# A change to a kernel

A Trainium2 kernel in raw Bass. Each change is traced through the code before it is run; then its result is given, and at the end why.

## The inputs

From the reference program:

~~~python
kernel_name = 'mk_lm_tower_d1_tok_ids1024_r4_aff61f'
~~~

The reference program's inputs, by name, type and shape:

~~~text
x: int32 [4, 1024]
L0_tok_weights: float32 [1026, 256]
L0_attn_w_attn: float32 [768, 256]
L0_attn_w_proj: float32 [256, 256]
L0_ffn_w1: float32 [1024, 256]
L0_ffn_b1: float32 [1024]
L0_ffn_w2: float32 [256, 1024]
L0_ffn_b2: float32 [256]
~~~

## The kernel

This version passes the check below. Parts that the changes do not touch are left out, as marked.

~~~python
from contextlib import ExitStack
import concourse.bass as bass
from concourse import mybir
ALU = mybir.AluOpType
ACT = mybir.ActivationFunctionType
AX = mybir.AxisListType
BF16 = mybir.dt.bfloat16
F32 = mybir.dt.float32
I32 = mybir.dt.int32
U32 = mybir.dt.uint32
P = 128
PAD_IDX = 1.0
SEP_ID = 4.0
HEADS = 16
SLOT = 32
RG = P // SLOT
LN_EPS = 1e-5
QMAX = 127.0
MIN_RANGE = 1e-6
MIN_MEAN = 1e-8
ROUND = 12582912.0
MASKED = -1e30
NO_CAP = 1e9
def lm_tower_kernel(nc, tokens, table, w_attn, w_proj, w1, b1, w2, b2, out):
    B, T = tokens.shape
    C = table.shape[1]
    D = C // HEADS
    DV = D + 1
    HID = w1.shape[0]
    NT = T // P
    KC = C // P
    HC = HID // P
    G4 = HEADS // RG
    HALF = P // 4 // 2
    RLAST = P - SLOT
    TAIL = T - P
    assert (P, KC, G4, RG, B) == (128, 2, 4, 4, 4)
    with ExitStack() as ctx:
        def sb(name, shape, dt):
            return ctx.enter_context(nc.sbuf_tensor(name, shape, dt))
        def sem(name):
            return ctx.enter_context(nc.semaphore(name))
        h = sb("h", [P, B, NT, C], F32)
        zqT = sb("zqT", [P, KC, B * T], BF16)
        w1T = sb("w1T", [P, KC, HID], BF16)
        w2T = sb("w2T", [P, HC, C], BF16)
        gq = sb("gq", [P, 2, HC, 512], BF16)
        identf = sb("identf", [P, P], F32)
        identb = sb("identb", [P, P], BF16)
        ones3 = sb("ones3", [SLOT, P], BF16)
        b1T = sb("b1T", [P, HC], F32)
        b1s = sb("b1s", [P, HC], F32)
        b2p = sb("b2p", [SLOT, C], BF16)
        sc = sb("sc", [P, 32], F32)
        gm = sb("gm", [P, B * HC], F32)
        gbuf = sb("gbuf", [P, B, HC, T], F32)
        arena = gbuf[:, :, :, :].rearrange("p b c t -> p (b c t)")
        z = arena[:, (B - 1) * HC * T:].rearrange("p (b t c) -> p b t c", b=B, t=NT)
        side = sb("side", [P, T + 384], F32)
        gqf = gq[:, :, :, :].rearrange("p i c n -> p (i c n)").bitcast(F32)
        zqf = zqT[:, :, :].rearrange("p k n -> p (k n)").bitcast(F32)
        areas = {"arena": arena[:, :(B - 1) * HC * T], "z": arena[:, (B - 1) * HC * T:], "side": side[:, :],
                 "gq": gqf, "zqT": zqf}
        top = {n: 0 for n in areas}
        def carve(words, dt=F32, area="arena"):
            a = areas[area][:, top[area]:top[area] + words]
            top[area] += words
            assert top[area] <= areas[area].shape[1], area
            return a if dt == F32 else a.bitcast(dt)
# ... lines 70 to 76 left out
        w2q = carve(KC * HID // 2, BF16).rearrange("p (o c) -> p o c", c=HID)
        wqkT = carve(KC * 2 * HEADS * SLOT).rearrange("p (k s n) -> p k s n", k=KC, s=2)
        wvT = carve(KC * C).rearrange("p (k n) -> p k n", k=KC)
        wpT = carve(KC * C).rearrange("p (k n) -> p k n", k=KC)
        w1row = carve(C)
        iota = carve(T, area="side")
        zq = gqf.bitcast(BF16).rearrange("p (b n) -> p b n", b=B)
        xf, notpad, valid, sepj = (carve(T, area="zqT")[0:B, :] for _ in range(4))
        xs, lastsep, pos = sepj.bitcast(I32), notpad, xf
        bat = carve(8)[0:B, :]
        idx = carve(B * NT, U32)
        nbi = carve(8, I32)
        xh = carve(B * C).rearrange("p (b c) -> p b c", b=B)
# ... lines 90 to 92 left out
        prob = carve(2 * HEADS * P).rearrange("p (i r g k) -> p i r g k", i=2, r=RG, g=G4)
# ... lines 94 to 109 left out
        gtab = carve(C, area="gq")
        mcount = carve(TAIL, area="gq")
        den = carve(TAIL, area="gq")
        rtab = carve(TAIL, area="gq")
        stats = carve(B * NT * 6, area="side").rearrange("p (n s) -> p n s", s=6)
        mv = carve(B * NT * 2, area="side").rearrange("p (n s) -> p n s", s=2)
        rstd = carve(B * NT)
        zm = carve(NT)
        b2f = carve(C, area="gq")[0:3, :]
        b2r = carve(C, area="gq")[0:3, :]
        b2h = carve(3 * C // 2, BF16, area="gq")[0:3, :].rearrange("p (i c) -> p i c", i=3)
        b2s = carve(2 * C)[0:3, :].rearrange("p (i c) -> p i c", i=2)
        ones = carve(P)
        wsum = carve(4)
# ... lines 124 to 137 left out
        ps = ctx.enter_context(nc.psum_tensor("ps", [P, 8, 512], F32))
        ATT_SC, ATT_INV, EXP_SC, OUT_SC = 0, 2, 4, 5
        W_MAX, W_ALL, W_SC, W_INV = 6, 8, 10, 12
        Z_MAX, Z_ALL, Z_SC, Z_INV, S1 = 14, 15, 16, 17, 18
        G_MAX, G_ALL, G_SC, G_INV, S2 = 19, 20, 21, 22, 23
        RMAGIC, MARK = 24, 25
        def col(i, n=1):
            return sc[:, i:i + n]
        s_x, s_wa, s_wp, s_row, s_w1, s_w2, s_b1, s_b2, s_fill = [
            sem(n) for n in ("s_x", "s_wa", "s_wp", "s_row", "s_w1", "s_w2", "s_b1", "s_b2", "s_fill")]
# ... lines 148 to 150 left out
        s_dch = sem("s_dch")
# ... lines 152 to 190 left out
        s_cols = sem("s_cols")
        s_bd = sem("s_bd")
        s_G = sem("s_G")
        s_Gev = sem("s_Gev")
        s_R = sem("s_R")
        s_tail = sem("s_tail")
        s_ht = sem("s_ht")
        s_mv = sem("s_mv")
        s_rstd = sem("s_rstd")
        s_zmax = sem("s_zmax")
        s_zall = sem("s_zall")
        s_s1 = sem("s_s1")
        s_zr = sem("s_zr")
        s_zq = sem("s_zq")
        s_zT = sem("s_zT")
        s_zTev = sem("s_zTev")
        s_h1 = sem("s_h1")
        s_gelu = sem("s_gelu")
        s_gred = sem("s_gred")
        s_gmax = sem("s_gmax")
        s_gall = sem("s_gall")
        s_s2 = sem("s_s2")
        s_gr = sem("s_gr")
        s_gq = sem("s_gq")
        s_o = sem("s_o")
        s_fin = sem("s_fin")
        s_out = sem("s_out")
# ... lines 218 to 226 left out
        def standing_wait(eng, s, value):
            eng.compute_val(value)
            eng.wait_ge(s_nb, 1)
            eng.wait_ge(s, value)
        def later_tiles(eng, begin, tile):
            eng.wait_ge(s_nb, 1)
            most = eng.value_load(nbi[0:1, B:B + 1], min_val=1, max_val=NT)
            with eng.If(most > 1):
                tiles, count = eng.alloc_register("tiles"), eng.alloc_register("count")
                eng.reg_mov(tiles, 0)
                eng.reg_mov(count, 0)
                begin()
                with eng.Fori(0, B) as b:
                    active = eng.value_load(nbi[0:1, bass.ds(b, 1)], min_val=1, max_val=NT)
                    with eng.Fori(1, NT) as t:
                        with eng.If(active > t):
                            n = eng.snap(tiles, min_val=0, max_val=B * NT)
                            tile(b, t, n, count)
                            eng.reg_add(tiles, tiles, 1)
                        eng.nop()
                    eng.nop()
                eng.nop()
        def key_blocks(eng, t, count, unit):
            with eng.Fori(0, t) as kb:
                unit(kb, eng.snap(count, min_val=0, max_val=B * NT * NT), False)
                eng.reg_add(count, count, 1)
            unit(t, eng.snap(count, min_val=0, max_val=B * NT * NT), True)
            eng.reg_add(count, count, 1)
        block = ctx.enter_context(nc.Block())
        @block.sync
        def _(sp):
            sp.dma_start(xs, tokens).then_inc(s_x, 16)
            sp.dma_start(b1r, b1.rearrange("(c p) -> c p", p=P)).then_inc(s_b1, 16)
            sp.dma_start(wa, w_attn.rearrange("(o p) c -> p o c", p=P)).then_inc(s_wa, 16)
            sp.dma_start(wp, w_proj.rearrange("(o p) c -> p o c", p=P)).then_inc(s_wp, 16)
            sp.dma_start(w1row, table[1:2, :].broadcast_to([P, C])).then_inc(s_row, 16)
            sp.dma_start(w1f.rearrange("p (o c) -> p o c", c=C),
                         w1.rearrange("(o p) c -> p o c", p=P)).then_inc(s_w1, 16)
            sp.dma_start(w2f.rearrange("p (o c) -> p o c", c=HID),
                         w2.rearrange("(o p) c -> p o c", p=P)).then_inc(s_w2, 16)
            sp.dma_start(b2f, b2.rearrange("(a c) -> a c", a=1).broadcast_to([3, C])).then_inc(s_b2, 16)
            sp.wait_ge(s_row, 16)
            for b in range(B):
                sp.dma_start(h[:, b, 1:, :], w1row.unsqueeze(1).broadcast_to([P, NT - 1, C])).then_inc(s_fill, 16)
            for n in range(2 * B):
                sp.wait_ge(s_fin, n + 1)
                b, t0 = n // 2, NT // 2 * (n % 2)
                sp.dma_start(out[b, t0 * P:(t0 + NT // 2) * P, :].rearrange("(t p) c -> p t c", p=P),
                             h[:, b, t0:t0 + NT // 2, :]).then_inc(s_out, 16)
            sp.wait_ge(s_out, 16 * 2 * B)
        @block.gpsimd
        def _(pool):
            chain = [0]
            def link(ins):
                chain[0] += 1
                ins.then_inc(s_pch, 1)
                pool.wait_ge(s_pch, chain[0])
            g = nc.gpsimd
            g.iota(iota, [[1, T]], base=0, channel_multiplier=0,
                   allow_small_or_imprecise_dtypes=True).then_inc(s_iota, 1)
            link(g.memset(identf[:, :], 0.0))
            g.affine_select(identf[:, :], identf[:, :], [[-1, P]], ALU.not_equal, 1.0, base=0,
                            channel_multiplier=1).then_inc(s_const, 1)
            pool.wait_ge(s_const, 1)
            g.tensor_copy(identb[:, :], identf[:, :]).then_inc(s_const, 1)
            g.memset(ones, 1.0).then_inc(s_const, 1)
            g.memset(wqkT.rearrange("p k s n -> p (k s n)"), 0.0).then_inc(s_const, 1)
# ... lines 294 to 301 left out
            link(g.memset(halves, -0.5))
            pool.wait_ge(s_idx, 1)
            for b in range(B):
                g.indirect_dma_start(h[:, b, 0, :], None, table,
# ... lines 306 to 321 left out
            g.tensor_tensor(rstd[:, 0:B], rstd[:, 0:B], halves[:, 0:B], ALU.pow).then_inc(s_rstd1, 1)
            pool.wait_ge(s_wmax, 1)
            g.partition_all_reduce(col(W_ALL, 2), col(W_MAX, 2), P, bass.bass_isa.ReduceOp.max).then_inc(s_wsc, 1)
            pool.wait_ge(s_wsc, 2)
            pool.wait_ge(s_w1, 16)
            link(g.tensor_scalar(w1f, w1f, col(W_INV), ROUND, ALU.mult, ALU.add))
            g.tensor_scalar(w1q.rearrange("p o c -> p (o c)"), w1f, -ROUND, 1.0, ALU.add,
                            ALU.mult).then_inc(s_w1q, 1)
            pool.wait_ge(s_w2, 16)
            link(g.tensor_scalar(w2f, w2f, col(W_INV + 1), ROUND, ALU.mult, ALU.add))
            g.tensor_scalar(w2q.rearrange("p o c -> p (o c)"), w2f, -ROUND, 1.0, ALU.add,
                            ALU.mult).then_inc(s_w2q, 1)
            def begin():
                pool.wait_ge(s_job, 4)
                pool.wait_ge(s_w1q, 1)
                pool.wait_ge(s_w2q, 1)
                g.memset(vals.rearrange("p t n -> p (t n)"), 1.0).then_inc(s_Bones, 1)
            def tile(b, t, n, count):
                standing_wait(pool, s_Bh, n + 1)
                g.tensor_copy(idxblk, idx[:, bass.ds(t * B + b, 1)]).then_inc(s_Bidx, 1)
                standing_wait(pool, s_Bidx, n + 1)
                g.indirect_dma_start(hblk, None, table,
                                     bass.IndirectOffsetOnAxis(ap=idxblk, axis=0)).then_inc(s_Bemb, 16)
                standing_wait(pool, s_Bmv, n + 1)
                g.tensor_scalar(brstd, bmv[:, 1:2], LN_EPS, None, ALU.add).then_inc(s_Bvar, 1)
                standing_wait(pool, s_Bvar, n + 1)
                g.tensor_tensor(brstd, brstd, halves[:, 0:1], ALU.pow).then_inc(s_Brstd, 1)
            later_tiles(pool, begin, tile)
            for t in range(NT):
                pool.wait_ge(s_mv, t + 1)
                link(g.tensor_scalar(rstd[:, B * t:B * t + B], mv[:, B * t:B * t + B, 1], LN_EPS, None, ALU.add))
                g.tensor_tensor(rstd[:, B * t:B * t + B], rstd[:, B * t:B * t + B], halves[:, 0:B],
                                ALU.pow).then_inc(s_rstd, 1)
            pool.wait_ge(s_zmax, 1)
            g.partition_all_reduce(col(Z_ALL), col(Z_MAX), P, bass.bass_isa.ReduceOp.max).then_inc(s_zall, 1)
            pool.wait_ge(s_gmax, 1)
            g.partition_all_reduce(col(G_ALL), col(G_MAX), P, bass.bass_isa.ReduceOp.max).then_inc(s_gall, 1)
        @block.scalar
        def _(act):
            a = nc.scalar
            def job(n, dst):
                act.wait_ge(s_job, n + 1)
                src = ps[:, 6 + n % 2, :].bitcast(BF16)[:, 0:512]
                if dst is wqkT:
                    src = src.rearrange("p (k h d) -> p k h d", k=KC, h=HEADS)
                    dst = wqkT[:, :, n, :].rearrange("p k (h s) -> p k h s", h=HEADS)[:, :, :, 0:D]
                else:
                    src = src.rearrange("p (k n) -> p k n", k=KC)
                a.copy(dst, src).then_inc(s_jobev, 1)
            act.wait_ge(s_const, 5)
            for n in range(2):
                job(n, wqkT)
            job(2, wvT)
            job(3, wpT)
            act.wait_ge(s_xhT, 1)
            a.copy(xhT, ps[:, 0:2, :]).then_inc(s_xhTev, 1)
            for i in range(2):
                act.wait_ge(s_v, i + 1)
                a.copy(vx[:, 2 * i:2 * i + 2, :, 0:D].rearrange("p b h d -> p (b h) d"),
                       ps[:, i, :].rearrange("p (n d) -> p n d", d=D)).then_inc(s_vev, 1)
            for n in range(1, 2 * G4, 2):
                act.wait_ge(s_qk, n + 1)
                a.copy(qkT[:, n // G4, n % G4, :], ps[:, 2 + n % 4, :]).then_inc(s_qkeva, 1)
            for b in range(B):
                act.wait_ge(s_sub, b + 1)
# ... lines 387 to 395 left out
            def tile(b, t, n, count):
                standing_wait(act, s_BxT, n + 1)
                a.copy(xblkT, ps[:, 0, 0:KC * P].rearrange("p (k n) -> p k n", k=KC)).then_inc(s_BxTe, 1)
                standing_wait(act, s_Bqkv, n + 1)
                a.copy(keys[:, 0, :].rearrange("p (g n) -> p g n", g=G4),
                       qkT[:, 1, :, bass.ds(b * P, P)]).then_inc(s_Bkv, 1)
                a.copy(vals[:, 0, :], vx[:, bass.ds(b, 1)].rearrange("p b h d -> p (b h d)")).then_inc(s_Bkv, 1)
                a.copy(qblk, ps[:, 3, :]).then_inc(s_Bkv, 1)
                a.copy(keys[:, bass.ds(t, 1), :].rearrange("p t n -> p (t n)"), ps[:, 2, :]).then_inc(s_Bkv, 1)
                a.copy(vals[:, bass.ds(t, 1), :].rearrange("p t (h d) -> p (t h) d", d=DV)[:, :, 0:D],
                       ps[:, 1, 0:C].rearrange("p (h d) -> p h d", d=D)).then_inc(s_Bkv, 1)
                standing_wait(act, s_Bkv, n * 5 + 5)
                def unit(kb, u, diagonal):
                    standing_wait(act, s_BO, u + 1)
                    a.copy(kblk, keys[:, bass.ds(kb, 1), :].rearrange("p t n -> p (t n)")).then_inc(s_Bst, 1)
                    a.copy(vblk, vals[:, bass.ds(kb, 1), :].rearrange("p t n -> p (t n)")).then_inc(s_Bst, 1)
                    standing_wait(act, s_Bsub, u + 1)
                    pb = prob[:, 0].rearrange("p r g k -> p (r g k)")
                    a.activation(pb, pb, ACT.Exp, scale=col(EXP_SC)).then_inc(s_Bexp, 1)
                    a.activation(alpha, alpha, ACT.Exp, scale=col(EXP_SC)).then_inc(s_Bexp, 1)
                key_blocks(act, t, count, unit)
                standing_wait(act, s_ByT, n + 1)
                a.copy(yblkT, ps[:, 1, 0:KC * P].rearrange("p (k n) -> p k n", k=KC)).then_inc(s_ByTe, 1)
            later_tiles(act, lambda: act.wait_ge(s_Bones, 1), tile)
            for i in range(4):
                job(4 + i, w1T[:, :, 256 * i:256 * i + 256])
            for i in range(4):
                job(8 + i, w2T[:, 2 * i:2 * i + 2, :])
            act.wait_ge(s_G, 1)
            a.copy(gtab, ps[:, 6, 0:C]).then_inc(s_Gev, 1)
            act.wait_ge(s_s1, 2)
            with act.Fori(0, B) as b:
                for c in range(HC):
                    act.wait_ge(s_h1, b * HC + (c + 1))
                    a.activation(gbuf[:, bass.ds(b, 1), c, :].rearrange("p b (u n) -> p (b u) n", u=2),
                                 ps[:, 2 * (c % 2):2 * (c % 2) + 2, :], ACT.Gelu,
                                 bias=b1s[:, c:c + 1], scale=col(S1)).then_inc(s_gelu, 1)
            act.wait_ge(s_s2, 1)
            with act.Fori(0, B) as b:
                for u in range(2):
                    gv = gbuf[:, bass.ds(b, 1), :, 512 * u:512 * u + 512].rearrange("p b c n -> p (b c) n")
                    a.activation(gv, gv, ACT.Identity, bias=col(RMAGIC), scale=col(G_INV)).then_inc(s_gr, 1)
        @block.vector
        def _(dve):
            v = nc.vector
            chain = [0]
            def link(ins):
                chain[0] += 1
                ins.then_inc(s_dch, 1)
                dve.wait_ge(s_dch, chain[0])
            def nextwait(ins):
                chain[0] += 1
                ins.then_inc(s_dch, 1)
                return chain[0]
            nextwait(v.memset(col(RMAGIC), ROUND))
            dve.wait_ge(s_x, 16)
            link(v.tensor_copy(xf, xs))
            dve.wait_ge(s_iota, 1)
            link(v.tensor_scalar(notpad, xf, PAD_IDX, None, ALU.not_equal))
            nextwait(v.tensor_tensor_scan(valid, notpad, notpad, 1.0, ALU.mult, ALU.mult))
            link(v.scalar_tensor_tensor(sepj, xf, SEP_ID, iota[0:B, :], ALU.is_equal, ALU.mult))
            link(v.tensor_tensor_scan(lastsep, sepj, sepj, 0.0, ALU.max, ALU.max))
            link(v.scalar_tensor_tensor(pos, iota[0:B, :], 1.0, lastsep, ALU.add, ALU.subtract))
            nextwait(v.tensor_tensor(pos, pos, valid, ALU.mult))
            link(v.tensor_reduce(bat[:, 0:1], valid, AX.X, ALU.add))
            link(v.tensor_scalar(bat[:, 1:2], bat[:, 0:1], 1.0 / P, -(P - 1.0) / (2 * P), ALU.mult, ALU.add))
# ... lines 462 to 513 left out
            def scores(b):
                dve.wait_ge(s_S, b + 1)
                link(v.tensor_reduce(smax[:, b], ps[:, 0:4, :].rearrange("p r (g k) -> p r g k", g=G4), AX.X,
                                     ALU.max))
                if b >= 2:
                    dve.wait_ge(s_T, RG * (b - 1))
                v.tensor_tensor(prob[:, b % 2].rearrange("p r g k -> p (r g) k"),
                                ps[:, 0:4, :].rearrange("p r (g k) -> p (r g) k", g=G4),
                                smax[:, b].rearrange("p r g -> p (r g)").unsqueeze(2).broadcast_to([P, HEADS, P]),
                                ALU.subtract).then_inc(s_sub, 1)
            def turned(b):
                for r in range(1, RG, 2):
                    dve.wait_ge(s_T, RG * b + r + 1)
                    v.tensor_copy(probT[:, r].rearrange("p g q -> p (g q)"), ps[:, 4 + r % 2, :]).then_inc(s_Tevd, 1)
# ... lines 528 to 564 left out
            def heads(x):
                return x.rearrange("p (g r d) -> p r g d", g=G4, r=RG)
            def tile(b, t, n, count):
                def done(ins):
                    ins.then_inc(s_Bd, 1)
                    dve.reg_add(dreg, dreg, 1)
                    standing_wait(dve, s_Bd, dve.snap(dreg, min_val=1, max_val=1 << 20))
# ... lines 572 to 626 left out
            def begin():
                dve.reg_mov(dreg, 0)
                dve.sem_inc(s_BOe, 1)
# ... lines 630 to 639 left out
            v.scalar_tensor_tensor(b2p[0:3, :], b2h[:, 2], identf[0:3, 2:3], b2s[:, 1], ALU.mult,
                                   ALU.add).then_inc(s_b2p, 1)
            dve.wait_ge(s_cols, 1)
            dve.wait_ge(s_poolc, 7)
# ... lines 644 to 647 left out
            dve.wait_ge(s_cols, 2)
            link(v.tensor_copy(decol, ps[:, 5, 0:2]))
            link(v.tensor_scalar(mcount, iota[:, P:T], jcol, 0.0, ALU.subtract, ALU.max))
            link(v.tensor_scalar(den, mcount, decol[:, 1:2], decol[:, 0:1], ALU.mult, ALU.add))
            link(v.reciprocal(den, den))
            v.scalar_tensor_tensor(rtab, mcount, cap, den, ALU.min, ALU.mult).then_inc(s_R, 1)
            dve.wait_ge(s_fill, 16 * B)
            def stat(t):
                for b in range(B):
                    nextwait(v.bn_stats(stats[:, B * t + b, :], h[:, b, t, :]))
                dve.wait_ge(s_dch, chain[0])
                for b in range(B):
                    ins = v.bn_aggr(mv[:, B * t + b, :], stats[:, B * t + b, :])
                    if b < B - 1:
                        nextwait(ins)
                ins.then_inc(s_mv, 1)
            def norm(t):
                dve.wait_ge(s_rstd, t + 1)
                for b in range(B):
                    n = nextwait(v.tensor_scalar(z[:, b, t, :], h[:, b, t, :], mv[:, B * t + b, 0:1],
                                                 rstd[:, B * t + b:B * t + b + 1], ALU.subtract, ALU.mult))
                dve.wait_ge(s_dch, n)
                nextwait(v.tensor_reduce(zm[:, t:t + 1], z[:, :, t, :], AX.XY, ALU.max, apply_absolute_value=True))
            dve.wait_ge(s_h2, B)
            stat(0)
            for t in range(1, NT):
                dve.wait_ge(s_tail, t)
                v.scalar_tensor_tensor(h[:, :, t, :], ps[:, 4 * (t % 2):4 * (t % 2) + 4, 0:C], col(OUT_SC),
                                       h[:, :, t, :], ALU.mult, ALU.add).then_inc(s_ht, 1)
                dve.wait_ge(s_ht, t)
                stat(t)
                norm(t - 1)
            norm(NT - 1)
            dve.wait_ge(s_dch, chain[0])
            v.tensor_reduce(col(Z_MAX), zm, AX.X, ALU.max).then_inc(s_zmax, 1)
            dve.wait_ge(s_zall, 1)
            link(v.tensor_scalar(col(Z_SC), col(Z_ALL), MIN_RANGE, 1.0 / QMAX, ALU.max, ALU.mult))
            link(v.reciprocal(col(Z_INV), col(Z_SC)))
            v.tensor_tensor(col(S1), col(Z_SC), col(W_SC), ALU.mult).then_inc(s_s1, 1)
            dve.wait_ge(s_s1, 1)
            v.tensor_scalar(b1s[:, :], b1T[:, :], col(S1), None, ALU.mult).then_inc(s_s1, 1)
            def zquant(b):
                zv = z[:, b].rearrange("p t c -> p (t c)")
                v.tensor_scalar(zv, zv, col(Z_INV), ROUND, ALU.mult, ALU.add).then_inc(s_zr, 1)
                dve.wait_ge(s_zr, b + 1)
                v.tensor_scalar(zq[:, b, :], zv, ROUND, None, ALU.subtract).then_inc(s_zq, 1)
            def zturned(b):
                for k in range(KC):
                    dve.wait_ge(s_zT, KC * b + k + 1)
                    v.tensor_copy(zqT[:, k, T * b:T * b + T], ps[:, 4 + k, :].bitcast(BF16)).then_inc(s_zTev, 1)
            zquant(0)
            for b in range(B):
                if b + 1 < B:
                    zquant(b + 1)
                zturned(b)
            with dve.Fori(0, B) as b:
                for c in range(HC):
                    dve.wait_ge(s_gelu, b * HC + (c + 1))
                    v.tensor_reduce(gm[:, bass.ds(b * HC + c, 1)],
                                    gbuf[:, bass.ds(b, 1), c, :].rearrange("p b n -> p (b n)"), AX.X, ALU.max,
                                    apply_absolute_value=True).then_inc(s_gred, 1)
            dve.wait_ge(s_gred, B * HC)
            v.tensor_reduce(col(G_MAX), gm[:, :], AX.X, ALU.max).then_inc(s_gmax, 1)
            dve.wait_ge(s_gall, 1)
            link(v.tensor_scalar(col(G_SC), col(G_ALL), MIN_RANGE, 1.0 / QMAX, ALU.max, ALU.mult))
            link(v.tensor_tensor(col(S2), col(G_SC), col(W_SC + 1), ALU.mult))
            v.reciprocal(col(G_INV), col(G_SC)).then_inc(s_s2, 1)
            def final(n, b, u):
                dve.wait_ge(s_o, n + 1)
                hv = h[:, bass.ds(b, 1), 4 * u:4 * u + 4, :].rearrange("p b (k t) c -> p (b k) (t c)", k=2)
                v.scalar_tensor_tensor(hv, ps[:, 4 * u:4 * u + 2, :], col(S2), hv, ALU.mult,
                                       ALU.add).then_inc(s_fin, 1)
            def ints(n, b, u, first):
                dve.wait_ge(s_gr, n + 1)
                if not first:
                    dve.wait_ge(s_o, n - 1)
                v.tensor_scalar(gq[:, u], gbuf[:, bass.ds(b, 1), :, 512 * u:512 * u + 512]
                                .rearrange("p b c n -> p (b c) n"), ROUND, None, ALU.subtract).then_inc(s_gq, 1)
            ints(0, 0, 0, True)
            ints(1, 0, 1, True)
            final(0, 0, 0)
            with dve.Fori(1, B) as b:
                ints(b * 2, b, 0, False)
                final(b * 2 - 1, b - 1, 1)
                ints(b * 2 + 1, b, 1, False)
                final(b * 2, b, 0)
            final(2 * B - 1, B - 1, 1)
        @block.tensor
        def _(pe):
            m = nc.tensor
            def job(n, srcs):
                if n >= 2:
                    pe.wait_ge(s_jobev, n - 1)
                bank = ps[:, 6 + n % 2, :].bitcast(BF16)
                for i, s in enumerate(srcs):
                    last = m.transpose(bank[:, P * i:P * i + P], s, identb[:, :])
                last.then_inc(s_job, 1)
# ... lines 745 to 750 left out
            m.transpose(ps[:, 4, 256:256 + HC], b1r, identf[0:HC, 0:HC])
            m.matmul(ps[0:1, 4, 128:128 + B], bat[:, 2:3], identf[0:B, 0:B], start=True, stop=True).then_inc(s_posT, 1)
            pe.wait_ge(s_wsum, 1)
            m.matmul(ps[:, 5, 0:2], ones, wsum[:, 0:2], start=True, stop=True).then_inc(s_wtot, 1)
            pe.wait_ge(s_wq, 1)
            for s in range(3):
# ... lines 757 to 801 left out
            def turn(b):
                pe.wait_ge(s_exp, b + 1)
                for r in range(RG):
                    n = RG * b + r
                    if n >= 2:
                        if n % 2:
                            pe.wait_ge(s_Tevd, (n - 2) // 2 + 1)
                        else:
                            pe.wait_ge(s_Teva, (n - 2) // 2 + 1)
                    for g in range(G4):
                        last = m.transpose(ps[:, 4 + r % 2, P * g:P * g + P], prob[:, b % 2, r, g, :], identf[:, :])
                    last.then_inc(s_T, 1)
# ... lines 814 to 923 left out
                                    bd[:, b, k].rearrange("p i h -> p (i h)"), wpT[:, k, :],
                                    start=(k == 0), stop=(k == KC - 1))
            last.then_inc(s_G, 1)
            pe.wait_ge(s_Gev, 1)
            pe.wait_ge(s_R, 1)
            pe.wait_ge(s_h2, B)
            for t in range(1, NT):
                if t >= 3:
                    pe.wait_ge(s_ht, t - 2)
                for b in range(B):
                    q = slice(SLOT * b, SLOT * b + SLOT)
                    last = m.matmul(ps[:, 4 * (t % 2) + b, 0:C], rtab[q, P * (t - 1):P * t], gtab[q, :],
                                    start=True, stop=True)
                last.then_inc(s_tail, 1)
            def zturn(b):
                pe.wait_ge(s_zq, b + 1)
                if b:
                    pe.wait_ge(s_zTev, KC * b)
                for k in range(KC):
                    for t in range(NT):
                        last = m.transpose(ps[:, 4 + k, :].bitcast(BF16)[:, P * t:P * t + P],
                                           zq[:, b, C * t + P * k:C * t + P * k + P], identb[:, :])
                    last.then_inc(s_zT, 1)
            def hidden(b, first):
                pe.wait_ge(s_zTev, KC * b + KC)
                for c in range(HC):
                    if not first or c >= 2:
                        pe.wait_ge(s_gelu, b * HC + (c - 1))
                    for k in range(KC):
                        for u in range(2):
                            last = m.matmul(ps[:, 2 * (c % 2) + u, :], w1T[:, k, P * c:P * c + P],
                                            zqT[:, k, bass.ds(b * T + 512 * u, 512)],
                                            start=(k == 0), stop=(k == KC - 1))
                    last.then_inc(s_h1, 1)
            pe.wait_ge(s_ht, NT - 1)
            zturn(0)
            for b in range(B):
                if b + 1 < B:
                    zturn(b + 1)
                hidden(b, b == 0)
            pe.wait_ge(s_b2p, 1)
            def second(n, u, first):
                pe.wait_ge(s_gq, n + 1)
                if not first:
                    pe.wait_ge(s_fin, n - 1)
                for i in range(4):
                    o = ps[:, 4 * u + i // 2, C * (i % 2):C * (i % 2) + C]
                    for c in range(HC):
                        m.matmul(o, gq[:, u, c, P * i:P * i + P], w2T[:, c, :], start=(c == 0), stop=False)
                    last = m.matmul(o, ones3[0:3, :], b2p[0:3, :], start=False, stop=True)
                last.then_inc(s_o, 1)
            pe.wait_ge(s_gelu, B * HC)
            second(0, 0, True)
            second(1, 1, True)
            with pe.Fori(1, B) as b:
                second(b * 2, 0, False)
                second(b * 2 + 1, 1, False)
_INS = ["x", "L0_tok_weights", "L0_attn_w_attn", "L0_attn_w_proj", "L0_ffn_w1", "L0_ffn_b1", "L0_ffn_w2",
        "L0_ffn_b2"]
def kernel(**inputs):
    import numpy as _np
    import concourse.bacc as _bacc
    from concourse import mybir as _mybir
    from concourse.bass_utils import run_bass_kernel_spmd as _run
    nc = _bacc.Bacc("TRN2", target_bir_lowering=False, num_devices=1)
    arrays, args = {}, []
    for name in _INS:
        a = _np.ascontiguousarray(inputs[name])
        arrays[f"in_{name}_dram"] = a
        args.append(nc.dram_tensor(f"in_{name}_dram", a.shape, _mybir.dt.from_np(a.dtype), kind="ExternalInput").ap())
    shape = (*inputs["x"].shape, inputs["L0_tok_weights"].shape[1])
    args.append(nc.dram_tensor("out_0_dram", shape, _mybir.dt.float32, kind="ExternalOutput").ap())
    lm_tower_kernel(nc, *args)
    r = _run(nc, [arrays], core_ids=[0])
    return r.results[0]["out_0_dram"]
~~~

## The check

Each version is built for the chip and then run in the instruction-level simulator with its race detector on. The run must end, and the outputs must be finite and agree with the reference within bounds. A version can fail by a data race, a semaphore race, a deadlock, NaN or inf, wrong values, a read of memory that it has not written, or a refusal by the build. The simulator fills memory that was never written with NaN and refuses most reads of bytes that still belong to an earlier tile.

## Change 1, to the kernel above

~~~diff
--- before.py
+++ after.py
@@ -34,6 +34,8 @@
     HALF = P // 4 // 2
     RLAST = P - SLOT
     TAIL = T - P
+    GT = 256
+    NG = T // GT
     assert (P, KC, G4, RG, B) == (128, 2, 4, 4, 4)
     with ExitStack() as ctx:
         def sb(name, shape, dt):
@@ -44,7 +46,7 @@
         zqT = sb("zqT", [P, KC, B * T], BF16)
         w1T = sb("w1T", [P, KC, HID], BF16)
         w2T = sb("w2T", [P, HC, C], BF16)
-        gq = sb("gq", [P, 2, HC, 512], BF16)
+        gq = sb("gq", [P, NG, HC, GT], BF16)
         identf = sb("identf", [P, P], F32)
         identb = sb("identb", [P, P], BF16)
         ones3 = sb("ones3", [SLOT, P], BF16)
@@ -55,7 +57,7 @@
         gm = sb("gm", [P, B * HC], F32)
         gbuf = sb("gbuf", [P, B, HC, T], F32)
         arena = gbuf[:, :, :, :].rearrange("p b c t -> p (b c t)")
-        z = arena[:, (B - 1) * HC * T:].rearrange("p (b t c) -> p b t c", b=B, t=NT)
+        zf = arena[:, (B - 1) * HC * T:].rearrange("p (k n) -> p k n", k=KC)
         side = sb("side", [P, T + 384], F32)
         gqf = gq[:, :, :, :].rearrange("p i c n -> p (i c n)").bitcast(F32)
         zqf = zqT[:, :, :].rearrange("p k n -> p (k n)").bitcast(F32)
@@ -80,7 +82,6 @@
         wpT = carve(KC * C).rearrange("p (k n) -> p k n", k=KC)
         w1row = carve(C)
         iota = carve(T, area="side")
-        zq = gqf.bitcast(BF16).rearrange("p (b n) -> p b n", b=B)
         xf, notpad, valid, sepj = (carve(T, area="zqT")[0:B, :] for _ in range(4))
         xs, lastsep, pos = sepj.bitcast(I32), notpad, xf
         bat = carve(8)[0:B, :]
@@ -114,6 +115,9 @@
         stats = carve(B * NT * 6, area="side").rearrange("p (n s) -> p n s", s=6)
         mv = carve(B * NT * 2, area="side").rearrange("p (n s) -> p n s", s=2)
         rstd = carve(B * NT)
+        nbias = carve(B * NT)
+        z, added = (prob[:, n].rearrange("p r g k -> p (r g k)").rearrange("p (i b c) -> p i b c", i=2, b=B)
+                    for n in range(2))
         zm = carve(NT)
         b2f = carve(C, area="gq")[0:3, :]
         b2r = carve(C, area="gq")[0:3, :]
@@ -194,16 +198,20 @@
         s_Gev = sem("s_Gev")
         s_R = sem("s_R")
         s_tail = sem("s_tail")
+        s_added = sem("s_added")
         s_ht = sem("s_ht")
         s_mv = sem("s_mv")
         s_rstd = sem("s_rstd")
         s_zmax = sem("s_zmax")
         s_zall = sem("s_zall")
         s_s1 = sem("s_s1")
+        s_nbias = sem("s_nbias")
+        s_z = sem("s_z")
+        s_zT = sem("s_zT")
+        s_zf = sem("s_zf")
         s_zr = sem("s_zr")
+        s_zq0 = sem("s_zq0")
         s_zq = sem("s_zq")
-        s_zT = sem("s_zT")
-        s_zTev = sem("s_zTev")
         s_h1 = sem("s_h1")
         s_gelu = sem("s_gelu")
         s_gred = sem("s_gred")
@@ -268,12 +276,12 @@
             sp.wait_ge(s_row, 16)
             for b in range(B):
                 sp.dma_start(h[:, b, 1:, :], w1row.unsqueeze(1).broadcast_to([P, NT - 1, C])).then_inc(s_fill, 16)
-            for n in range(2 * B):
+            for n in range(B * NG):
                 sp.wait_ge(s_fin, n + 1)
-                b, t0 = n // 2, NT // 2 * (n % 2)
-                sp.dma_start(out[b, t0 * P:(t0 + NT // 2) * P, :].rearrange("(t p) c -> p t c", p=P),
-                             h[:, b, t0:t0 + NT // 2, :]).then_inc(s_out, 16)
-            sp.wait_ge(s_out, 16 * 2 * B)
+                b, t0 = n // NG, GT // P * (n % NG)
+                sp.dma_start(out[b, t0 * P:t0 * P + GT, :].rearrange("(t p) c -> p t c", p=P),
+                             h[:, b, t0:t0 + GT // P, :]).then_inc(s_out, 16)
+            sp.wait_ge(s_out, 16 * B * NG)
         @block.gpsimd
         def _(pool):
             chain = [0]
@@ -347,13 +355,27 @@
                 standing_wait(pool, s_Bvar, n + 1)
                 g.tensor_tensor(brstd, brstd, halves[:, 0:1], ALU.pow).then_inc(s_Brstd, 1)
             later_tiles(pool, begin, tile)
-            for t in range(NT):
+            def deviation(t):
                 pool.wait_ge(s_mv, t + 1)
                 link(g.tensor_scalar(rstd[:, B * t:B * t + B], mv[:, B * t:B * t + B, 1], LN_EPS, None, ALU.add))
                 g.tensor_tensor(rstd[:, B * t:B * t + B], rstd[:, B * t:B * t + B], halves[:, 0:B],
                                 ALU.pow).then_inc(s_rstd, 1)
+            deviation(0)
+            pool.wait_ge(s_fill, 16 * B)
+            for t in range(1, NT):
+                pool.wait_ge(s_added, t)
+                g.tensor_tensor(h[:, :, t, :], h[:, :, t, :], added[:, t % 2], ALU.add).then_inc(s_ht, 1)
+                if t > 1:
+                    deviation(t - 1)
+            deviation(NT - 1)
             pool.wait_ge(s_zmax, 1)
             g.partition_all_reduce(col(Z_ALL), col(Z_MAX), P, bass.bass_isa.ReduceOp.max).then_inc(s_zall, 1)
+            pool.wait_ge(s_s1, 1)
+            for b in range(1, B):
+                link(g.tensor_scalar(zf[:, :, T * b:T * b + T], zf[:, :, T * b:T * b + T], col(Z_INV), ROUND,
+                                     ALU.mult, ALU.add))
+                g.tensor_scalar(zqT[:, :, T * b:T * b + T], zf[:, :, T * b:T * b + T], -ROUND, 1.0, ALU.add,
+                                ALU.mult).then_inc(s_zq, 1)
             pool.wait_ge(s_gmax, 1)
             g.partition_all_reduce(col(G_ALL), col(G_MAX), P, bass.bass_isa.ReduceOp.max).then_inc(s_gall, 1)
         @block.scalar
@@ -422,18 +444,49 @@
             for i in range(4):
                 job(8 + i, w2T[:, 2 * i:2 * i + 2, :])
             act.wait_ge(s_G, 1)
-            a.copy(gtab, ps[:, 6, 0:C]).then_inc(s_Gev, 1)
+            a.activation(gtab, ps[:, 6, 0:C], ACT.Identity, scale=col(OUT_SC)).then_inc(s_Gev, 1)
+            def normalise(t):
+                act.wait_ge(s_nbias, t + 1)
+                if t >= 2:
+                    act.wait_ge(s_zT, t - 1)
+                for b in range(B):
+                    n = B * t + b
+                    a.activation(z[:, t % 2, b, :], h[:, b, t, :], ACT.Identity, bias=nbias[:, n:n + 1],
+                                 scale=rstd[:, n:n + 1]).then_inc(s_z, 1)
+            def turned(t):
+                act.wait_ge(s_zT, t + 1)
+                a.copy(zf.rearrange("p k (b t n) -> p t (k b) n", b=B, t=NT)[:, t],
+                       ps[:, 4 + 2 * (t % 2):6 + 2 * (t % 2), :].rearrange("p k (b n) -> p (k b) n",
+                                                                           b=B)).then_inc(s_zf, 1)
+            def fetch(t):
+                act.wait_ge(s_tail, t)
+                if t >= 3:
+                    act.wait_ge(s_ht, t - 2)
+                a.copy(added[:, t % 2], ps[:, 0:B, C * (t % 2):C * (t % 2) + C]).then_inc(s_added, 1)
+            fetch(1)
+            fetch(2)
+            for t in range(NT):
+                normalise(t)
+                if t + 3 < NT:
+                    fetch(t + 3)
+                if t:
+                    turned(t - 1)
+            turned(NT - 1)
+            act.wait_ge(s_s1, 1)
+            for u in range(2):
+                zv = zf[:, :, 512 * u:512 * u + 512]
+                a.activation(zv, zv, ACT.Identity, bias=col(RMAGIC), scale=col(Z_INV)).then_inc(s_zr, 1)
             act.wait_ge(s_s1, 2)
-            with act.Fori(0, B) as b:
-                for c in range(HC):
-                    act.wait_ge(s_h1, b * HC + (c + 1))
-                    a.activation(gbuf[:, bass.ds(b, 1), c, :].rearrange("p b (u n) -> p (b u) n", u=2),
-                                 ps[:, 2 * (c % 2):2 * (c % 2) + 2, :], ACT.Gelu,
-                                 bias=b1s[:, c:c + 1], scale=col(S1)).then_inc(s_gelu, 1)
+            for n in range(B * HC):
+                b, c = n // HC, n % HC
+                act.wait_ge(s_h1, n + 1)
+                a.activation(gbuf[:, b, c, :].rearrange("p (u n) -> p u n", u=2),
+                             ps[:, 2 * (n % 4):2 * (n % 4) + 2, :], ACT.Gelu,
+                             bias=b1s[:, c:c + 1], scale=col(S1)).then_inc(s_gelu, 1)
             act.wait_ge(s_s2, 1)
             with act.Fori(0, B) as b:
-                for u in range(2):
-                    gv = gbuf[:, bass.ds(b, 1), :, 512 * u:512 * u + 512].rearrange("p b c n -> p (b c) n")
+                for i in range(NG):
+                    gv = gbuf[:, bass.ds(b, 1), :, GT * i:GT * i + GT].rearrange("p b c n -> p (b c) n")
                     a.activation(gv, gv, ACT.Identity, bias=col(RMAGIC), scale=col(G_INV)).then_inc(s_gr, 1)
         @block.vector
         def _(dve):
@@ -651,7 +704,6 @@
             link(v.tensor_scalar(den, mcount, decol[:, 1:2], decol[:, 0:1], ALU.mult, ALU.add))
             link(v.reciprocal(den, den))
             v.scalar_tensor_tensor(rtab, mcount, cap, den, ALU.min, ALU.mult).then_inc(s_R, 1)
-            dve.wait_ge(s_fill, 16 * B)
             def stat(t):
                 for b in range(B):
                     nextwait(v.bn_stats(stats[:, B * t + b, :], h[:, b, t, :]))
@@ -661,23 +713,26 @@
                     if b < B - 1:
                         nextwait(ins)
                 ins.then_inc(s_mv, 1)
-            def norm(t):
+            def bias(t):
                 dve.wait_ge(s_rstd, t + 1)
-                for b in range(B):
-                    n = nextwait(v.tensor_scalar(z[:, b, t, :], h[:, b, t, :], mv[:, B * t + b, 0:1],
-                                                 rstd[:, B * t + b:B * t + b + 1], ALU.subtract, ALU.mult))
-                dve.wait_ge(s_dch, n)
-                nextwait(v.tensor_reduce(zm[:, t:t + 1], z[:, :, t, :], AX.XY, ALU.max, apply_absolute_value=True))
+                dve.wait_ge(s_mv, t + 1)
+                v.scalar_tensor_tensor(nbias[:, B * t:B * t + B], mv[:, B * t:B * t + B, 0], -1.0,
+                                       rstd[:, B * t:B * t + B], ALU.mult, ALU.mult).then_inc(s_nbias, 1)
+            def largest(t):
+                dve.wait_ge(s_zf, t + 1)
+                nextwait(v.tensor_reduce(zm[:, t:t + 1], zf.rearrange("p k (b t n) -> p t (k b) n", b=B, t=NT)[:, t],
+                                         AX.XY, ALU.max, apply_absolute_value=True))
             dve.wait_ge(s_h2, B)
             stat(0)
             for t in range(1, NT):
-                dve.wait_ge(s_tail, t)
-                v.scalar_tensor_tensor(h[:, :, t, :], ps[:, 4 * (t % 2):4 * (t % 2) + 4, 0:C], col(OUT_SC),
-                                       h[:, :, t, :], ALU.mult, ALU.add).then_inc(s_ht, 1)
                 dve.wait_ge(s_ht, t)
                 stat(t)
-                norm(t - 1)
-            norm(NT - 1)
+                bias(t - 1)
+                if t >= 3:
+                    largest(t - 3)
+            bias(NT - 1)
+            for t in range(NT - 3, NT):
+                largest(t)
             dve.wait_ge(s_dch, chain[0])
             v.tensor_reduce(col(Z_MAX), zm, AX.X, ALU.max).then_inc(s_zmax, 1)
             dve.wait_ge(s_zall, 1)
@@ -686,20 +741,10 @@
             v.tensor_tensor(col(S1), col(Z_SC), col(W_SC), ALU.mult).then_inc(s_s1, 1)
             dve.wait_ge(s_s1, 1)
             v.tensor_scalar(b1s[:, :], b1T[:, :], col(S1), None, ALU.mult).then_inc(s_s1, 1)
-            def zquant(b):
-                zv = z[:, b].rearrange("p t c -> p (t c)")
-                v.tensor_scalar(zv, zv, col(Z_INV), ROUND, ALU.mult, ALU.add).then_inc(s_zr, 1)
-                dve.wait_ge(s_zr, b + 1)
-                v.tensor_scalar(zq[:, b, :], zv, ROUND, None, ALU.subtract).then_inc(s_zq, 1)
-            def zturned(b):
-                for k in range(KC):
-                    dve.wait_ge(s_zT, KC * b + k + 1)
-                    v.tensor_copy(zqT[:, k, T * b:T * b + T], ps[:, 4 + k, :].bitcast(BF16)).then_inc(s_zTev, 1)
-            zquant(0)
-            for b in range(B):
-                if b + 1 < B:
-                    zquant(b + 1)
-                zturned(b)
+            for u in range(2):
+                dve.wait_ge(s_zr, u + 1)
+                v.tensor_scalar(zqT[:, :, 512 * u:512 * u + 512], zf[:, :, 512 * u:512 * u + 512], ROUND, None,
+                                ALU.subtract).then_inc(s_zq0, 1)
             with dve.Fori(0, B) as b:
                 for c in range(HC):
                     dve.wait_ge(s_gelu, b * HC + (c + 1))
@@ -712,26 +757,29 @@
             link(v.tensor_scalar(col(G_SC), col(G_ALL), MIN_RANGE, 1.0 / QMAX, ALU.max, ALU.mult))
             link(v.tensor_tensor(col(S2), col(G_SC), col(W_SC + 1), ALU.mult))
             v.reciprocal(col(G_INV), col(G_SC)).then_inc(s_s2, 1)
-            def final(n, b, u):
+            def final(n, b, i):
                 dve.wait_ge(s_o, n + 1)
-                hv = h[:, bass.ds(b, 1), 4 * u:4 * u + 4, :].rearrange("p b (k t) c -> p (b k) (t c)", k=2)
-                v.scalar_tensor_tensor(hv, ps[:, 4 * u:4 * u + 2, :], col(S2), hv, ALU.mult,
-                                       ALU.add).then_inc(s_fin, 1)
-            def ints(n, b, u, first):
+                hv = h[:, bass.ds(b, 1), 2 * i:2 * i + 2, :].rearrange("p b t c -> p (b t c)")
+                v.scalar_tensor_tensor(hv, ps[:, i, :], col(S2), hv, ALU.mult, ALU.add).then_inc(s_fin, 1)
+            def ints(n, b, i, first):
                 dve.wait_ge(s_gr, n + 1)
                 if not first:
-                    dve.wait_ge(s_o, n - 1)
-                v.tensor_scalar(gq[:, u], gbuf[:, bass.ds(b, 1), :, 512 * u:512 * u + 512]
+                    dve.wait_ge(s_o, n - (NG - 1))
+                v.tensor_scalar(gq[:, i], gbuf[:, bass.ds(b, 1), :, GT * i:GT * i + GT]
                                 .rearrange("p b c n -> p (b c) n"), ROUND, None, ALU.subtract).then_inc(s_gq, 1)
-            ints(0, 0, 0, True)
-            ints(1, 0, 1, True)
-            final(0, 0, 0)
+            for i in range(NG):
+                ints(i, 0, i, True)
+                if i >= 2:
+                    final(i - 2, 0, i - 2)
             with dve.Fori(1, B) as b:
-                ints(b * 2, b, 0, False)
-                final(b * 2 - 1, b - 1, 1)
-                ints(b * 2 + 1, b, 1, False)
-                final(b * 2, b, 0)
-            final(2 * B - 1, B - 1, 1)
+                for i in range(NG):
+                    ints(b * NG + i, b, i, False)
+                    if i < 2:
+                        final(b * NG + i - 2, b - 1, NG + i - 2)
+                    else:
+                        final(b * NG + i - 2, b, i - 2)
+            for i in range(NG - 2, NG):
+                final((B - 1) * NG + i, B - 1, i)
         @block.tensor
         def _(pe):
             m = nc.tensor
@@ -927,57 +975,62 @@
             pe.wait_ge(s_Gev, 1)
             pe.wait_ge(s_R, 1)
             pe.wait_ge(s_h2, B)
-            for t in range(1, NT):
+            def later(t):
                 if t >= 3:
-                    pe.wait_ge(s_ht, t - 2)
+                    pe.wait_ge(s_added, t - 2)
                 for b in range(B):
                     q = slice(SLOT * b, SLOT * b + SLOT)
-                    last = m.matmul(ps[:, 4 * (t % 2) + b, 0:C], rtab[q, P * (t - 1):P * t], gtab[q, :],
-                                    start=True, stop=True)
+                    last = m.matmul(ps[:, b, C * (t % 2):C * (t % 2) + C],
+                                    rtab[q, P * (t - 1):P * t], gtab[q, :], start=True, stop=True)
                 last.then_inc(s_tail, 1)
-            def zturn(b):
-                pe.wait_ge(s_zq, b + 1)
-                if b:
-                    pe.wait_ge(s_zTev, KC * b)
-                for k in range(KC):
-                    for t in range(NT):
-                        last = m.transpose(ps[:, 4 + k, :].bitcast(BF16)[:, P * t:P * t + P],
-                                           zq[:, b, C * t + P * k:C * t + P * k + P], identb[:, :])
-                    last.then_inc(s_zT, 1)
-            def hidden(b, first):
-                pe.wait_ge(s_zTev, KC * b + KC)
+            def zturn(t):
+                pe.wait_ge(s_z, B * t + B)
+                if t >= 2:
+                    pe.wait_ge(s_zf, t - 1)
+                for k in range(KC):
+                    for b in range(B):
+                        last = m.transpose(ps[:, 4 + 2 * (t % 2) + k, P * b:P * b + P],
+                                           z[:, t % 2, b, P * k:P * k + P], identf[:, :])
+                last.then_inc(s_zT, 1)
+            for t in range(1, NT):
+                later(t)
+                if t >= 2:
+                    zturn(t - 2)
+            zturn(NT - 2)
+            zturn(NT - 1)
+            def hidden(b, c, first):
+                if not first:
+                    pe.wait_ge(s_gelu, b * HC + (c - 3))
+                for k in range(KC):
+                    for u in range(2):
+                        last = m.matmul(ps[:, 2 * (c % 4) + u, :], w1T[:, k, P * c:P * c + P],
+                                        zqT[:, k, bass.ds(b * T + 512 * u, 512)],
+                                        start=(k == 0), stop=(k == KC - 1))
+                last.then_inc(s_h1, 1)
+            pe.wait_ge(s_zq0, 2)
+            for c in range(HC):
+                hidden(0, c, c < 4)
+            with pe.Fori(1, B) as b:
+                pe.wait_ge(s_zq, b)
                 for c in range(HC):
-                    if not first or c >= 2:
-                        pe.wait_ge(s_gelu, b * HC + (c - 1))
-                    for k in range(KC):
-                        for u in range(2):
-                            last = m.matmul(ps[:, 2 * (c % 2) + u, :], w1T[:, k, P * c:P * c + P],
-                                            zqT[:, k, bass.ds(b * T + 512 * u, 512)],
-                                            start=(k == 0), stop=(k == KC - 1))
-                    last.then_inc(s_h1, 1)
-            pe.wait_ge(s_ht, NT - 1)
-            zturn(0)
-            for b in range(B):
-                if b + 1 < B:
-                    zturn(b + 1)
-                hidden(b, b == 0)
+                    hidden(b, c, False)
             pe.wait_ge(s_b2p, 1)
-            def second(n, u, first):
+            def second(n, i, first):
                 pe.wait_ge(s_gq, n + 1)
                 if not first:
-                    pe.wait_ge(s_fin, n - 1)
-                for i in range(4):
-                    o = ps[:, 4 * u + i // 2, C * (i % 2):C * (i % 2) + C]
+                    pe.wait_ge(s_fin, n - (NG - 1))
+                for j in range(GT // P):
+                    o = ps[:, i, C * j:C * j + C]
                     for c in range(HC):
-                        m.matmul(o, gq[:, u, c, P * i:P * i + P], w2T[:, c, :], start=(c == 0), stop=False)
+                        m.matmul(o, gq[:, i, c, P * j:P * j + P], w2T[:, c, :], start=(c == 0), stop=False)
                     last = m.matmul(o, ones3[0:3, :], b2p[0:3, :], start=False, stop=True)
                 last.then_inc(s_o, 1)
             pe.wait_ge(s_gelu, B * HC)
-            second(0, 0, True)
-            second(1, 1, True)
+            for i in range(NG):
+                second(i, i, True)
             with pe.Fori(1, B) as b:
-                second(b * 2, 0, False)
-                second(b * 2 + 1, 1, False)
+                for i in range(NG):
+                    second(b * NG + i, i, False)
 _INS = ["x", "L0_tok_weights", "L0_attn_w_attn", "L0_attn_w_proj", "L0_ffn_w1", "L0_ffn_b1", "L0_ffn_w2",
         "L0_ffn_b2"]
 def kernel(**inputs):
~~~

### Trace

1. Hunks in order.
- Constants: `GT = 256`, `NG = T // GT`. With T=1024, NT=8, C=256 and HC=8 (four `job(8 + i)` of two rows of `w2T`), NG=4.
- `gq` becomes [P,4,8,256], the same bytes.
- `z` becomes `zf` [P,2,4096] over the last quarter of `gbuf`; `zq` goes.
- `nbias` adds 32 words; `z` and `added` alias `prob[:,0]` and `prob[:,1]`.
- Semaphores: `s_added`, `s_nbias`, `s_z`, `s_zf`, `s_zq0` are new; `s_zTev` goes.
- Sync: 16 output DMAs of two tiles each.
- Pool: `deviation`, the add into `h`, quantisation for b=1..3.
- ACT: scaled `gtab`, `fetch`, `normalise`, `turned`, `s_zr`, Gelu over four bank pairs, GT-wide rounding.
- DVE: the `h` update and `norm` go; `bias`, `largest`, b=0 quantisation, 256-wide `ints` and `final` come.
- PE: `later` moves to banks 0-3, halved by parity; fp32 `zturn` on banks 4-7; `hidden` over 8 banks; `second` on bank i.

2. Aliases. One `prob[:,n]` holds HEADS*P=2048 words, equal to i*b*c = 2*4*256, so both views fit. `added` is first written by `fetch(1)` after `s_tail` 1. PE issues that only after `pe.wait_ge(s_h2, B)` and after its own earlier `prob` transposes. ACT and DVE softmax work feeds those transposes. The alias closes there. Arena growth is 128 bytes per partition and its total cannot be formed from the printed lines.

3. `fetch` and `added`. Can slot t%2 be overwritten early? `fetch(3)` waits `act.wait_ge(s_ht, t - 2)`, value 1, which Pool raises after reading `added` slot 1. Pool waits `s_added` t before reading. `fetch(7)` waits 5, the add of tile 5, same slot. Closed by those waits.

4. Deadlock in the tail pipeline.
- First trips: `fetch(1)` and `fetch(2)` need tails 1 and 2, which PE issues without `s_added`. Pool adds tile 1 (`s_ht` 1), then tile 2. DVE does `stat(1)`, `bias(0)`, so `normalise(0)` runs. `zturn(0)` needs `s_z` 4, then `later(3)` needs `s_added` 1, and `fetch(3)` gets tail 3.
- Middle: `normalise(2)` needs `s_nbias` 3. `bias(2)` follows `stat(3)`, needing `s_ht` 3 and `s_added` 3; `fetch(3)` precedes in ACT order. DVE `largest(0)` comes after `bias(2)` and needs `turned(0)`, which ACT issues before `normalise(2)`. `later(5)` follows `zturn(2)`, needing `s_z` 12 and `s_zf` 1.
- Last: `fetch(7)` follows `normalise(4)`; PE reaches `later(7)` after `zturn(4)`, which needs `s_z` 20. `zturn(7)` needs `s_zf` 6, from `turned(5)`.
No cycle appears.

5. PSUM in `later`. The old line used `ps[:, 4 * (t % 2) + b, 0:C]`, putting alternate tiles on different banks. The new one writes `ps[:, b, C * (t % 2):C * (t % 2) + C]`: tile 1 in columns 256-511 of banks 0-3, tile 2 in columns 0-255 of the same banks. ACT reads `ps[:, 0:B, C * (t % 2):C * (t % 2) + C]`, all four banks and 128 partitions.
Is `later(2)` ordered after `fetch(1)`? Its only added guard is `if t >= 3: pe.wait_ge(s_added, t - 2)`, so t=2 has none. PE increments `s_tail` to 1 and goes directly into the four matmuls of `later(2)`, while that increment releases ACT to read banks 0-3. `later(3)` waits `s_added` 1 and can run beside `fetch(2)`, which needs `s_added` 2 to be finished. `later(4)` beside `fetch(3)` is likewise not excluded.
The bytes are disjoint, but the Trainium skill's PSUM page says that a TensorE write and a ScalarE read in one bank × quadrant collide even at disjoint columns, and asks for semaphores by bank. Separate halves therefore do not close it: an unordered PSUM bank conflict exists from t=2.

6. `has_written` on shared banks. Each `later` matmul is a complete start/stop group, and so is each group j of `second`, issued sequentially. No open group has its bits cleared. That part is sound.

7. `zturn` and `turned`. Tile 0 uses banks 4,5 and tile 1 banks 6,7; tile 2 waits `s_zf` 1. ACT reads bank 6 for `gtab` before `s_Gev`, which PE awaits; DVE reads `decol` in bank 5 before `s_R`. Transpose input and output are both F32 with `identf`. These banks are properly guarded.

8. `z` slots. `normalise(2)` waits `s_zT` 1, so slot 0 has been consumed by PE. `normalise(7)` waits `s_zT` 6. `zturn(t)` waits `B * t + B`. Closed.

9. Scaling and normalisation. `gtab` now carries OUT_SC, replacing the factor in the removed DVE line. The writer of OUT_SC is in left-out lines, so its order with ACT cannot be checked here. `nbias` = -mean*rstd with scale rstd equals the old (h-mean)*rstd. `bias` waits `s_rstd` and `s_mv` t+1. The moved `s_fill` wait sits in Pool before its first add; later readers follow through `s_ht`.

10. Quantisation. `zmax` follows every `largest`. Pool waits `s_s1` 1, after Z_INV's linked reciprocal; ACT waits the same. ACT covers b=0 in halves, DVE subtracts after `s_zr` u+1, Pool covers b=1..3, disjoint columns of `zf` and `zqT`. Pool operands are SBUF only. Gelu writes `gbuf[:,3]`, over `zf`, only once `s_h1` is 25, which needs `s_zq` 3. All `zf` reads have ended by then.

11. `hidden` and Gelu. Use n and use n-4 share a bank pair, since 8 is a multiple of 4. `s_gelu` >= b*8+c-3 means Gelu n-4 is done. First use of banks 4-7 follows `s_zq0` 2, hence all `turned`; banks 0-3 follow every `fetch` by the same chain. Four pairs never share a bank between engines.

12. Output phase. `second(n)` waits `s_fin` n-3 and `ints(n)` waits `s_o` n-3. At n=4, `final(0)` is already done; `ints(4)` then precedes `final(2)`. The last `final` calls are n=14 and 15, and Sync waits 16*16. Bank i is used by PE and DVE in turn, under `s_o` and `s_fin`. Consistent.

13. Weighing: arithmetic, buffer reuse and progress hold in the printed lines. The fault is step 5: PE writes and ACT reads of banks 0-3 with no order by bank, met at tile 2, before quantisation or output. Tail 1 itself releases the read while PE proceeds immediately, so overlap is to be expected. The forecast is a PSUM bank conflict, reported as a data race; the remaining chance is that the check looks at bytes alone.

Verdict before the run: it fails with a data race (chance of passing: 24 in 100).

### Result

The version failed with a data race.

~~~text
PsumBankConflict: PSUM bank conflict (core 0): Activation READ(ps) and the earlier PE WRITE(ps) both use PSUM bank 0, partitions 0-31, and nothing orders them: the earlier instruction is PE instruction #347 and engine Activation is only synchronized with PE instructions through #346.
Prior Instruction I-2409 :  PE Matmult out=[dt.float32@ps_set:[[4096, 128], [1, 256]]] in=[dt.float32@gq_set:[[4096, 32], [1, 256]], dt.float32@gq_set+2176:[[4096, 32], [1, 128]]] start_tensor_calc=True stop_tensor_calc=True tile_size=(32, 128) tile_position=(0, 0) 
Current Instruction I-549 : ACT TensorCopy wait:S[s_tail]>=1 out=[dt.float32@gbuf_set+14704:[[32768, 128], [1, 1024]]] in=[dt.float32@ps_set+256:[[4096, 128], [512, 4], [1, 256]]]  update:S[s_added]++1
~~~

## Trying a fix

Step 5 found this fault. PE #347, I-2409, is `later(2)`'s first matmul: offset 0 is bank 0, rtab offset 2176 is tile 2. I-549 is `fetch(1)`, reading from column 256. `later(t)` must wait for `fetch(t - 1)`; banks 4-7 belong to `zturn`.

~~~diff
--- before.py
+++ after.py
@@ -977,6 +977,6 @@
             pe.wait_ge(s_h2, B)
             def later(t):
-                if t >= 3:
-                    pe.wait_ge(s_added, t - 2)
+                if t >= 2:
+                    pe.wait_ge(s_added, t - 1)
                 for b in range(B):
                     q = slice(SLOT * b, SLOT * b + SLOT)
~~~

`fetch(t)` waits for tail t, and `later(t + 1)` now waits for `s_added` t, so PE and ACT take turns on banks 0-3. For t from 4, `later(t)` follows `zturn(t - 3)` and needs `fetch(t - 1)`, which ACT issues before `normalise(t - 3)`, so no cycle arises. No space or semaphore count changes. The remaining risk is a hidden fault in the rewritten quantisation or output phases, whose waits recount correctly. Chance of passing: 87 in 100.

The patched version passed the check.

The run confirms the added wait: banks 0-3 pass the check and no second fault appears; the patched version was not run on a chip. The patch cures the fault. It gives up the overlap of `later(2)` with `fetch(1)`. For t of 3 and up the raised count adds no order, since `zturn(t - 3)` already waits for `normalise(t - 3)`, which ACT issues after `fetch(t - 1)`. The column halves stay, though one would now do.

## Why change 1 failed

The deciding rule is stated by the message and by the Trainium skill's PSUM page: PE and ACT are kept apart by bank × quadrant, not by address. Before the change, `ps[:, 4 * (t % 2) + b, 0:C]` put alternate tiles in different banks. That page reports `PSUM_COLLISION` and mostly wrong reads where two such accesses overlap in time, disjoint columns included.

The trace in hindsight. The trace's forecast was right by the right cause: step 5 found `later(2)` unguarded beside `fetch(1)`.

Two extensions in step 5 are false. "`later(3)` waits `s_added` 1 and can run beside `fetch(2)`": `zturn(0)`, earlier on PE, waits `s_z` 4, raised by `normalise(0)`, which follows `fetch(2)` on ACT's strict FIFO. "`later(4)` beside `fetch(3)` is likewise not excluded": `zturn(1)` waits `s_z` 8, from `normalise(1)`, after `fetch(3)`. Only t=2 was open.

The result settles step 13's doubt whether the check looks at bytes alone: it reports the two accesses for sharing bank 0 and partitions 0-31, although their columns are disjoint. Step 9 left OUT_SC open on unprinted lines, and step 2 left the arena total open; the patched version passed with both unchanged.

To carry over. When double buffering moves from separate PSUM banks to column halves of one bank, check that each TensorE write is ordered, before or after, against every access by another engine to either half of that bank in the same quadrants, and count order that is reached through intervening instructions.
